# ViT tower: rescheduling of the weight splits, the mask constants and the last attention units, with new small PSUM bank assignments

A Trainium2 kernel in raw Bass, reviewed for correctness before it was run.

## The reference

~~~python
import numpy as np
import jax
import jax.numpy as jnp
def _softmax(x, axis=-1):
    return jax.nn.softmax(x, axis=axis)
def _gelu(x):
    return jax.nn.gelu(x, approximate=True)
def _silu(x):
    return jax.nn.silu(x)
def _sigmoid(x):
    return jax.nn.sigmoid(x)
def _layernorm(x, axis=-1, eps=1e-05):
    m = jnp.mean(x, axis=axis, keepdims=True)
    v = jnp.var(x, axis=axis, keepdims=True)
    return (x - m) / jnp.sqrt(v + eps)
def _scatter_add(tgt, idx, src, axis=0):
    return tgt.at[idx].add(src)
def _segment_sum(src, seg, n):
    return jax.ops.segment_sum(src, seg, n)
kernel_name = 'mk_vit_tower_d1_tok_img768_r4_dde462'
def setup_inputs(seed: int=0):
    np.random.seed(seed)
    _w = jnp.asarray
    def _rec_inputs():
        import jax
        import jax.numpy as jnp
        _rk = jax.random.key(seed)
        x = -0.00040386 + 0.999972 * jax.random.normal(jax.random.fold_in(_rk, 1), (2, 3, 64, 64), jnp.float32)
        return x
    x = _rec_inputs()
    def _L0_tok_setup():
        import jax, jax.numpy as jnp
        import numpy as np
        PATCH = 4
        SHIFT = PATCH // 2
        EMBED = 192
        PATCH_DIM = 3 * 3 * PATCH * PATCH
        key = jax.random.key(seed)
        k1, k2 = jax.random.split(key)
        x = jax.random.normal(k1, (64, 3, 64, 64), dtype=jnp.float32)
        ln_gamma = jnp.ones((PATCH_DIM,), dtype=jnp.float32)
        ln_beta = jnp.zeros((PATCH_DIM,), dtype=jnp.float32)
        W = jax.random.normal(k2, (PATCH_DIM, EMBED), dtype=jnp.float32) * 0.02
        b = jnp.zeros((EMBED,), dtype=jnp.float32)
        return {'x': x, 'ln_gamma': ln_gamma, 'ln_beta': ln_beta, 'W': W, 'b': b}
    _L0_tok_all = _L0_tok_setup()
    _L0_tok_in = {k: v for k, v in _L0_tok_all.items() if k in ('ln_gamma', 'ln_beta', 'W', 'b')}
    del _L0_tok_all
    def _L0_attn_setup():
        import jax, jax.numpy as jnp
        import numpy as np
        B, S, D, H = (8, 256, 192, 12)
        HS = D // H
        key = jax.random.key(seed)
        k1, k2, k3 = jax.random.split(key, 3)
        x = jax.random.normal(k1, (B, S, D), dtype=jnp.float32)
        W_attn = jax.random.normal(k2, (D, 3 * H * HS), dtype=jnp.float32) * 0.02
        b_attn = jnp.zeros((3 * H * HS,), dtype=jnp.float32)
        W_proj = jax.random.normal(k3, (H * HS, D), dtype=jnp.float32) * 0.02
        b_proj = jnp.zeros((D,), dtype=jnp.float32)
        return {'x': x, 'W_attn': W_attn, 'b_attn': b_attn, 'W_proj': W_proj, 'b_proj': b_proj}
    _L0_attn_all = _L0_attn_setup()
    _L0_attn_in = {k: v for k, v in _L0_attn_all.items() if k in ('W_attn', 'b_attn', 'W_proj', 'b_proj')}
    del _L0_attn_all
    def _L0_ffn_setup():
        import jax, jax.numpy as jnp
        import numpy as np
        DIM = 192
        HIDDEN = 192
        NUM_EXPERTS = 4
        B, S = (16, 512)
        key = jax.random.key(seed)
        ks = jax.random.split(key, 7)
        sd = 1.0 / np.sqrt(DIM)
        sh = 1.0 / np.sqrt(HIDDEN)
        return {'x': jax.random.normal(ks[0], (B, S, DIM), dtype=jnp.float32), 'router_w': jax.random.uniform(ks[1], (DIM, NUM_EXPERTS), jnp.float32, -sd, sd), 'router_b': jax.random.uniform(ks[2], (NUM_EXPERTS,), jnp.float32, -sd, sd), 'w1': jax.random.uniform(ks[3], (NUM_EXPERTS, DIM, HIDDEN), jnp.float32, -sd, sd), 'b1': jax.random.uniform(ks[4], (NUM_EXPERTS, HIDDEN), jnp.float32, -sd, sd), 'w2': jax.random.uniform(ks[5], (NUM_EXPERTS, HIDDEN, DIM), jnp.float32, -sd, sd), 'b2': jax.random.uniform(ks[6], (NUM_EXPERTS, DIM), jnp.float32, -sd, sd)}
    _L0_ffn_all = _L0_ffn_setup()
    _L0_ffn_in = {k: v for k, v in _L0_ffn_all.items() if k in ('router_w', 'router_b', 'w1', 'b1', 'w2', 'b2')}
    del _L0_ffn_all
    return {'x': x, 'L0_tok_ln_gamma': _L0_tok_in['ln_gamma'], 'L0_tok_ln_beta': _L0_tok_in['ln_beta'], 'L0_tok_W': _L0_tok_in['W'], 'L0_tok_b': _L0_tok_in['b'], 'L0_attn_W_attn': _L0_attn_in['W_attn'], 'L0_attn_b_attn': _L0_attn_in['b_attn'], 'L0_attn_W_proj': _L0_attn_in['W_proj'], 'L0_attn_b_proj': _L0_attn_in['b_proj'], 'L0_ffn_router_w': _L0_ffn_in['router_w'], 'L0_ffn_router_b': _L0_ffn_in['router_b'], 'L0_ffn_w1': _L0_ffn_in['w1'], 'L0_ffn_b1': _L0_ffn_in['b1'], 'L0_ffn_w2': _L0_ffn_in['w2'], 'L0_ffn_b2': _L0_ffn_in['b2']}
def reference(x, L0_tok_ln_gamma, L0_tok_ln_beta, L0_tok_W, L0_tok_b, L0_attn_W_attn, L0_attn_b_attn, L0_attn_W_proj, L0_attn_b_proj, L0_ffn_router_w, L0_ffn_router_b, L0_ffn_w1, L0_ffn_b1, L0_ffn_w2, L0_ffn_b2):
    import jax
    import jax.numpy as jnp
    def _L0_tok_ref(x, ln_gamma, ln_beta, W, b):
        import jax, jax.numpy as jnp
        import numpy as np
        PATCH = 4
        SHIFT = PATCH // 2
        EMBED = 192
        PATCH_DIM = 3 * 3 * PATCH * PATCH
        s = SHIFT
        p = PATCH
        xp = jnp.pad(x, ((0, 0), (0, 0), (s, s), (s, s)))
        x_up = xp[..., :-2 * s, s:-s]
        x_left = xp[..., s:-s, :-2 * s]
        out = jnp.concatenate([x, x_up, x_left], axis=1)
        B, C, H, Wd = out.shape
        h, w = (H // p, Wd // p)
        out = out.reshape(B, C, h, p, w, p).transpose(0, 2, 4, 3, 5, 1).reshape(B, h * w, p * p * C)
        mu = jnp.mean(out, axis=-1, keepdims=True)
        var = jnp.var(out, axis=-1, keepdims=True)
        out = (out - mu) * jax.lax.rsqrt(var + 1e-05) * ln_gamma + ln_beta
        return out @ W + b
    def _L0_attn_ref(x, W_attn, b_attn, W_proj, b_proj):
        import jax, jax.numpy as jnp
        import numpy as np
        B, S, D, H = (8, 256, 192, 12)
        HS = D // H
        b, s, d = x.shape
        qkv = (x @ W_attn + b_attn).reshape(b, s, 3, H, HS)
        q, k, v = (qkv[:, :, 0], qkv[:, :, 1], qkv[:, :, 2])
        scale = jnp.sqrt(jnp.asarray(HS, dtype=x.dtype))
        scores = jnp.einsum('bqhd,bkhd->bhqk', q, k) / scale
        causal = jnp.tril(jnp.ones((s, s), dtype=bool))
        scores = jnp.where(causal, scores, -jnp.inf)
        attn = jax.nn.softmax(scores, axis=-1)
        out = jnp.einsum('bhqk,bkhd->bqhd', attn, v).reshape(b, s, H * HS)
        return out @ W_proj + b_proj
    def _L0_ffn_ref(x, router_w, router_b, w1, b1, w2, b2):
        import jax, jax.numpy as jnp
        import numpy as np
        DIM = 192
        HIDDEN = 192
        NUM_EXPERTS = 4
        B, S = (16, 512)
        logits = jnp.einsum('bsd,de->bse', x, router_w) + router_b
        probs = jax.nn.softmax(logits, axis=-1)
        idx = jnp.argmax(probs, axis=-1)
        dispatch = jax.nn.one_hot(idx, NUM_EXPERTS, dtype=x.dtype)
        h = jnp.einsum('bsd,edh->besh', x, w1) + b1[None, :, None, :]
        h = jax.nn.gelu(h, approximate=False)
        y = jnp.einsum('besh,ehd->besd', h, w2) + b2[None, :, None, :]
        out = jnp.einsum('besd,bse->bsd', y, dispatch)
        out = out + x
        return out
    h = _L0_tok_ref(x, L0_tok_ln_gamma, L0_tok_ln_beta, L0_tok_W, L0_tok_b)
    h = h + _L0_attn_ref(_layernorm(h, axis=-1), L0_attn_W_attn, L0_attn_b_attn, L0_attn_W_proj, L0_attn_b_proj)
    h = h + _L0_ffn_ref(_layernorm(h, axis=-1), L0_ffn_router_w, L0_ffn_router_b, L0_ffn_w1, L0_ffn_b1, L0_ffn_w2, L0_ffn_b2)
    return h
_drawn_inputs = setup_inputs
def setup_inputs(seed=0):
    import zlib
    import numpy as np
    out = dict(_drawn_inputs(seed))
    spreads = {'L0_tok_ln_gamma': (1.0, 0.2),
     'L0_tok_ln_beta': (0.0, 0.1),
     'L0_tok_b': (0.0, 0.1),
     'L0_attn_b_attn': (0.0, 0.1),
     'L0_attn_b_proj': (0.0, 0.1)}
    factors = {'L0_ffn_b1': 4.78}
    for name, (base, spread) in spreads.items():
        noise = np.random.default_rng([zlib.crc32(name.encode()), seed]).standard_normal(out[name].shape)
        drawn = base * np.exp(spread * noise) if base else spread * noise
        out[name] = jnp.asarray(drawn.astype(out[name].dtype))
    for name, factor in factors.items():
        out[name] = (out[name] * factor).astype(out[name].dtype)
    return out
~~~

## The kernel before

This version passed the check below.

Parts that the change does not touch are left out, as marked.

~~~python
import concourse.bass as bass
from concourse import mybir
from contextlib import ExitStack
def vit_tower(nc, x, tok_gamma, tok_beta, tok_w, tok_b, w_attn, b_attn, w_proj, b_proj,
              router_w, router_b, w1, b1, w2, b2, out):
    fp32 = mybir.dt.float32
    fp32r = mybir.dt.float32r
    bf16 = mybir.dt.bfloat16
    ALU = mybir.AluOpType
    ACT = mybir.ActivationFunctionType
    AX = mybir.AxisListType
    P = 128
    B, C, IMG, _ = x.shape
    PATCH = 4
    SHIFT = PATCH // 2
    G = IMG // PATCH
    ROWS = C * PATCH
    KINDS = 3
    FK = ROWS * PATCH
    F = KINDS * FK
    FB = F - P
    D = tok_w.shape[1]
    DB = D - P
    S = G * G
    TPB = S // P
    NT = B * TPB
    TOK = B * S
    H = 12
    HS = D // H
    HG = 4
    NG = H // HG
    UNITS = B * NG
    PAIRS = H // 2
    SLOT = 4 * HS
    NE, HID = router_w.shape[1], w1.shape[2]
    NH = NE * HID
    HC = NH // P
    TOK_EPS = 1e-5
    EPS = 1e-5
    SCALE = float(HS) ** -0.5
    MASKED = -1e30
    START = (36,)
    FILL = {"tok_t": (0, 2, 0, 0), "tok": (0, 13, 0, 0), "x2_t": (0, 2)}
    STEADY = {("max_t", 0): (("pv", 0), 4),
              ("qkv", 3): (("pv", 0), 4)}
    OFF = float(2 ** 30)
    ctx = ExitStack()
    with ctx:
        def sb(name, shape, dt=fp32):
            return ctx.enter_context(nc.sbuf_tensor(name, shape, dt))
        def sem(name):
            return ctx.enter_context(nc.semaphore(name))
# ... lines 53 to 63 left out
        qkvw_lo = sb("qkvw_lo", [P, 2, 3 * D], fp32r)
        rw = sb("rw", [P, 3, NE])
        rw_hi = sb("rw_hi", [P, 3, NE], fp32r)
        rw_lo = sb("rw_lo", [P, 2, NE], fp32r)
        w1_sb = sb("w1_sb", [P, 3, NH])
        w1_hi = sb("w1_hi", [P, 3, NH], fp32r)
        w1_lo = sb("w1_lo", [P, 2, NH], fp32r)
        NB1, NB2 = 3 * D // DB, NH // DB
        bias_in = sb("bias_in", [DB, NB1 + NB2 + 1])
        bias_parts = sb("bias_parts", [DB, 2, NB1 + NB2 + 1], fp32r)
        qkv_bias = sb("qkv_bias", [2, 3 * D], fp32r)
        r_bias = sb("r_bias", [2, NE], fp32r)
        projw = sb("projw", [P, NG, TPB, D])
        projb = sb("projb", [P, D])
        w2_sb = sb("w2_sb", [P, HC, D])
        b2_sb = sb("b2_sb", [NE, D])
        b2_hi = sb("b2_hi", [NE, D], fp32r)
        b2_lo = sb("b2_lo", [NE, D], fp32r)
        ident = sb("ident", [P, P])
# ... lines 83 to 101 left out
        ft_b = sb("ft_b", [FB + 1, TOK])
        h = sb("h", [P, NT, D])
        halves = sb("halves", [P, 2, 2 * H, 4, HS], fp32r)
        qk_t = sb("qk_t", [P, NG, 4, TOK], fp32r)
        v_aug = sb("v_aug", [P, NT, 2 * H + 1, HS])
        neg_max = sb("neg_max", [P, 2, TPB, HG])
        max_parts = sb("max_parts", [P, 2, TPB, 2, 2, SLOT], fp32r)
        probs = sb("probs", [P, 2, HG * (S + P)])
        recip = sb("recip", [P, 2, P])
        ctx_t = sb("ctx_t", [P, B, NG, P])
        best = sb("best", [P, NT])
        tie = sb("tie", [P, NT, NE])
        onehot = sb("onehot", [P, NT, NE])
        onehot_t = sb("onehot_t", [NE, TOK], fp32r)
        others_t = sb("others_t", [NE + 2, TOK], fp32r)
        hidden = sb("hidden", [P, B, HC, S])
        skip = sb("skip", [P, NT, D])
        result = sb("result", [P, NT, D])
        big = [ctx.enter_context(nc.psum_tensor(f"big{i}", [P, 3 * 512], fp32)) for i in range(2)]
        small = [ctx.enter_context(nc.psum_tensor(f"small{i}", [P, 512], fp32)) for i in range(2)]
        ORDER = []
        ORDER += [(stage, int(n)) for stage, n in (use.split() for use in (
            "tok_t 0, tok_t 1, tok 0, tok 1, split 0, x2_t 0, x2_t 1, tok_t 2, tok_t 3, qkv 0, qkv 1, low 0, tok 2, tok 3, v 0, low 1,"
            "v 1, xn 1, turn 0, turn 1, split 1,"
            "scores 0, x2_t 2, x2_t 3, qkv 2, low 2, v 2, max_t 0, weights 0, scores 1, expo 0, qkv 3, low 3, v 3, max_t 1, turn 2, scores 2, turn 3, pv 0, max_t 2, expo 1,"
            "scores 3, expo 2, pv 1, max_t 3, scores 4, expo 3, pv 2, max_t 4, scores 5, expo 4,"
            "proj 0, pv 3, max_t 5, norm 0, split 2, expo 5, pv 4, x3_t 0, pv 5, route 0, hidden 0, proj 1, more 0,"
            "onehot_t 0, more 1, mask 0, mask 1, mask 2, norm 1, split 3, y 0, x3_t 1, y 1, route 1, hidden 1, onehot_t 1,"
            "more 2, mask 3, mask 4, more 3, mask 5, y 2, y 3").split(","))]
        BIG = [use for use in ORDER if use[0] in ("qkv", "turn", "scores", "expo", "x3_t", "hidden")]
        def small_bank(use):
            if use[0] in ("tok_t", "tok", "x2_t", "y"):
                return use[1] % 2
            return int(use[0] == "pv" and use[1] < UNITS - 1 or use in (("route", 0), ("onehot_t", 0)))
        SMALL = [[use for use in ORDER if use not in BIG and use[0] not in ("v", "low", "xn", "split", "weights", "norm", "more", "mask") and small_bank(use) == w]
                 for w in range(2)]
        def big_use(what):
            n = BIG.index(what)
            return n % 2, n // 2
        def small_use(what):
            w = 0 if what in SMALL[0] else 1
            return w, SMALL[w].index(what)
        img_in, up_in, zero_in = sem("img_in"), sem("up_in"), sem("zero_in")
        first_in = sem("first_in")
        pad_done = sem("pad_done")
        patches_done = sem("patches_done")
        tokens_in = [sem(f"tokens_in{t}") for t in range(NT)]
        tokw_in, qkvw_in, projw_in, rw_in = sem("tokw_in"), sem("qkvw_in"), sem("projw_in"), sem("rw_in")
        projb_in, h_biased = sem("projb_in"), sem("h_biased")
        w1_in, w2_in = sem("w1_in"), sem("w2_in")
        gb_in = sem("gb_in")
        consts = sem("consts")
        idents = sem("idents")
        ones_set = sem("ones_set")
        ftb_full, ftb_done = sem("ftb_full"), sem("ftb_done")
        stats_done, aggr_done = sem("stats_done"), sem("aggr_done")
        dve_step = sem("dve_step")
        pool_step = sem("pool_step")
# ... lines 160 to 164 left out
        turn_full = sem("turn_full")
        turned = [sem(f"turned{g}") for g in range(NG)]
        max_split = sem("max_split")
        maxt_done = sem("maxt_done")
# ... lines 169 to 176 left out
        qkvw_hi_done, qkvw_lo_done = sem("qkvw_hi_done"), sem("qkvw_lo_done")
        weights_hi, weights_lo = sem("weights_hi"), sem("weights_lo")
        bias_loaded, bias_split, bias_rows, hid_set = (sem(n) for n in ("bias_loaded", "bias_split", "bias_rows", "hid_set"))
        bias_zero, bias_hi, hid_b1 = sem("bias_zero"), sem("bias_hi"), sem("hid_b1")
# ... lines 181 to 192 left out
        def cols(t):
            return slice(P * t, P * t + P)
        def regroup(queue, t):
            i0 = B * (G // TPB) * (t % TPB) + t // TPB
# ... lines 197 to 205 left out
        def _(sp):
# ... lines 207 to 227 left out
            sp.dma_start(w2_sb[:], w2.rearrange("e n d -> (e n) d").rearrange("(c p) d -> p c d", p=P))\
                .then_inc(w2_in, 16)
            sp.dma_start(b2_sb[:], b2).then_inc(w2_in, 16)
            sp.wait_ge(proj_zero, 1)
            heads = w_proj.rearrange("(g j d) n -> j d g n", g=NG, j=HG)
# ... lines 233 to 245 left out
        def _(pool):
            step = [0]
            def link(ins):
                step[0] += 1
                ins.then_inc(pool_step, 1)
                pool.wait_ge(pool_step, step[0])
            link(nc.gpsimd.memset(ident[:], 0.0))
            link(nc.gpsimd.affine_select(out=ident[:], in_=ident[:], compare_op=ALU.not_equal, fill=1.0,
# ... lines 254 to 261 left out
            nc.gpsimd.memset(bias_in[:], 0.0).then_inc(bias_zero, 1)
            pool.wait_ge(bias_zero, 1)
            with nc.allow_non_contiguous_dma(reason="small vectors"):
                pool.dma_start(bias_in[:, 0:NB1], b_attn.rearrange("(p c) -> p c", c=NB1)).then_inc(bias_loaded, 16)
                pool.dma_start(bias_in[:, NB1:NB1 + NB2],
                               b1.rearrange("e n -> (e n)").rearrange("(p c) -> p c", c=NB2)).then_inc(bias_loaded, 16)
                pool.dma_start(bias_in[0:NE, NB1 + NB2:], router_b.rearrange("(p c) -> p c", c=1))\
                    .then_inc(bias_loaded, 16)
            pool.wait_ge(patches_done, 4)
            regroup(pool, 3)
            n_rstd = [0]
            def rstds(b):
                n_rstd[0] += 1
                pool.wait_ge(var_done, n_rstd[0])
                s = slice(TPB * b, TPB * b + TPB)
                nc.gpsimd.tensor_tensor(rstd[:, s], var_eps[:, s], minus_half[:], ALU.pow).then_inc(rstd_done, 1)
            def causal(u):
                pool.wait_ge(exp_done, u + 1)
                on = probs[:, u % 2, 0:HG * S].rearrange("p (g q) -> p g q", g=HG)[:, :, 0:P]
                off = probs[:, u % 2, HG * S:].rearrange("p (g q) -> p g q", g=HG)
# ... lines 282 to 285 left out
            def skips(b):
                pool.wait_ge(xn_done, 2 * NT + TPB * b + TPB)
                s = slice(TPB * b, TPB * b + TPB)
                nc.gpsimd.tensor_tensor(skip[:, s, :], h[:, s, :], xn[:, s, 0:D], ALU.add)\
                    .then_inc(skip_done, 1)
            def low_halves(lo, w, hi, c):
                return nc.gpsimd.tensor_tensor(lo[:, c, :], w[:, c, :], hi[:, c, :].bitcast(fp32), ALU.subtract)
            rstds(0)
            rstds(1)
            plain = halves[:].bitcast(fp32)
            nc.gpsimd.memset(plain[:, :, 0:H, 0, :], 0.0).then_inc(slots_set, 1)
            nc.gpsimd.memset(plain[:, :, H:2 * H, 0, 2:HS], 0.0).then_inc(slots_set, 1)
            nc.gpsimd.memset(plain[:, :, H:2 * H, 0, 0:2], 1.0).then_inc(slots_set, 1)
            for stage, n in ORDER:
                if stage == "expo":
                    causal(n)
                if stage == "tok" and n % TPB == TPB - 1:
                    rstds(n // TPB)
                    if n > TPB:
                        nc.gpsimd.memset(projw[:], 0.0).then_inc(proj_zero, 1)
                    if n < TPB:
                        pool.wait_ge(qkvw_hi_done, 1)
                        low_halves(qkvw_lo, qkvw, qkvw_hi, 0).then_inc(qkvw_lo_done, 1)
                if stage == "qkv" and n == 0:
                    nc.gpsimd.memset(max_parts[:].bitcast(fp32), 0.0).then_inc(consts, 1)
                    link(nc.gpsimd.memset(expert_rows[:], 0.0))
                    ev = expert_rows[:].rearrange("e (f n) -> e f n", f=NE)
                    nc.gpsimd.affine_select(out=ev, in_=ev, compare_op=ALU.not_equal, fill=OFF, base=0,
                                            pattern=[[-1, NE], [0, HID]], channel_multiplier=1).then_inc(consts, 1)
                    for e in range(NE):
                        link(nc.gpsimd.memset(first_wins[:, :, e:e + 1], float(NE - e)))
                if stage == "weights":
                    pool.wait_ge(projb_in, 16)
                    for b in range(B):
                        pool.wait_ge(xn_done, NT + TPB * b + TPB)
                        s = slice(TPB * b, TPB * b + TPB)
                        nc.gpsimd.tensor_tensor(h[:, s, :], h[:, s, :], projb[:].unsqueeze(1).to_broadcast([P, TPB, D]),
                                                ALU.add).then_inc(h_biased, 1)
                    pool.wait_ge(weights_hi, 5)
                    for lo, w, hi in ((rw_lo, rw, rw_hi), (w1_lo, w1_sb, w1_hi)):
                        for c in range(2):
                            low_halves(lo, w, hi, c).then_inc(weights_lo, 1)
                    nc.gpsimd.tensor_tensor(b2_lo[:], b2_sb[:], b2_hi[:].bitcast(fp32), ALU.subtract)\
                        .then_inc(weights_lo, 1)
                if stage == "proj":
                    rstds(n)
                    skips(n)
        @block.scalar
        def _(act):
            def affine_in(n, vec):
                planes = vec.rearrange("(q c a) -> c q a", c=F // 16, a=1)
                with nc.allow_non_contiguous_dma(reason="a small vector"):
                    act.dma_start(gb_a[:, n:n + 1], planes[0:P // 16]).then_inc(gb_in, 16)
                    act.dma_start(gb_b[0:FB, n:n + 1], planes[P // 16:]).then_inc(gb_in, 16)
            for b in range(B):
                rows = x[b, :, SHIFT:IMG - SHIFT, :].rearrange("c (i r) w -> i c (r w)", r=PATCH)
                act.dma_start(img_up[B + b:B * G:B, :, :].rearrange("i (c r) w -> i c (r w)", c=C),
                              rows).then_inc(up_in, 16)
            affine_in(0, tok_gamma)
            act.wait_ge(patches_done, 4)
            regroup(act, 1)
            affine_in(1, tok_beta)
            act.wait_ge(warm_set, 1)
            nc.scalar.activation(first_act[:], warm[:, 0:1], ACT.Identity)
            def small_in(what):
                w, n = small_use(what)
                act.wait_ge(small_full[w], n + 1)
                return w
            def tok_turned(t):
                w = small_in(("tok_t", t))
                nc.scalar.activation(ft_a[:, cols(t)], small[w][:, 0:P], ACT.Identity, bias=gb_a[:, 1:2],
                                     scale=gb_a[:, 0:1]).then_inc(ft_done, 1)
            def turned_copy(t):
                w = small_in(("x2_t", t))
                nc.scalar.activation(xt[:, :, cols(t)], small[w][:, 0:3 * P].rearrange("p (c q) -> p c q", c=3),
                                     ACT.Copy).then_inc(x2t_done, 1)
            def x_high(n):
                for t in range(TPB * (n % B), TPB * (n % B) + TPB):
                    act.wait_ge(xn_done, NT * (1 + n // B) + t + 1)
                    nc.scalar.activation(xs[:, t, 0, :], xn[:, t, :], ACT.Copy).then_inc(xhi_done, 1)
            def split_high(t):
                a, n = big_use(("qkv", t))
                act.wait_ge(qk_full, t + 1)
                if t >= 2:
                    a2, n2 = big_use(("turn", t - 2))
                    act.wait_ge(big_full[a2], n2 + 1)
                q = big[a][:, 0:D].rearrange("p (n d) -> p n d", n=H)
                k = big[a][:, D:2 * D].rearrange("p (n d) -> p n d", n=H)
                nc.scalar.activation(halves[:, t % 2, 0:H, 1:3, :], q.unsqueeze(2).to_broadcast([P, H, 2, HS]),
                                     ACT.Copy).then_inc(hi_done, 1)
                nc.scalar.activation(halves[:, t % 2, H:2 * H, 1:4:2, :],
                                     k.unsqueeze(2).to_broadcast([P, H, 2, HS]), ACT.Copy).then_inc(hi_done, 1)
            def values_in(t):
                a, n = big_use(("qkv", t))
                act.wait_ge(big_full[a], n + 1)
                v = big[a][:, 512:512 + D].rearrange("p (n d) -> p n d", n=H)
                nc.scalar.activation(v_aug[:, t, 1:2 * H:2, :], v, ACT.Copy).then_inc(v_done, 1)
            def turned_halves(t):
                a, m = big_use(("turn", t))
                for g in (0, 2):
                    if g == 0:
                        act.wait_ge(turn_full, 2 * t + 1)
                    else:
                        act.wait_ge(big_full[a], m + 1)
                    nc.scalar.activation(qk_t[:, g, :, cols(t)],
                                         big[a][:, 512 * g:512 * g + 512].rearrange("p (n q) -> p n q", n=4),
                                         ACT.Copy).then_inc(turned[g], 1)
            def max_rows(u):
                w = small_in(("max_t", u))
                b, g = u // NG, u % NG
                for r0 in (0, SLOT):
                    nc.scalar.activation(qk_t[r0:r0 + 2, g, 0:2, S * b:S * b + S],
                                         small[w][r0:r0 + 2, :].rearrange("p (n q) -> p n q", n=2),
                                         ACT.Copy).then_inc(maxt_done, 1)
            def exps(u):
                a, n = big_use(("expo", u))
                act.wait_ge(big_full[a], n + 1)
                if u >= 2:
                    w, m = small_use(("pv", u - 2))
                    act.wait_ge(small_full[w], m + 1)
                nc.scalar.activation(probs[:, u % 2, :], big[a][:, :], ACT.Exp, scale=SCALE).then_inc(exp_done, 1)
            def gelu(n):
                b, c = n // (HC // 2), n % (HC // 2) * 2
                a, _ = big_use(("hidden", b))
                act.wait_ge(hidden_full, n + 1)
                nc.scalar.activation(hidden[:, b, c:c + 2, :],
                                     big[a][:, S * c:S * (c + 2)].rearrange("p (c q) -> p c q", c=2),
                                     ACT.Gelu).then_inc(hidden_done, 1)
            def qkvw_high(c):
                nc.scalar.activation(qkvw_hi[:, c, :], qkvw[:, c, :], ACT.Copy).then_inc(qkvw_hi_done, 1)
            act.wait_ge(gb_in, 16 * 4)
            act.wait_ge(ones_set, 2)
            for stage, n in ORDER:
                if stage == "tok_t":
                    tok_turned(n)
                if (stage, n) == ("tok_t", 1):
                    act.wait_ge(qkvw_in, 16 * 4)
                    qkvw_high(0)
                    qkvw_high(1)
                if stage == "weights":
                    act.wait_ge(rw_in, 16 * 4)
                    nc.scalar.activation(rw_hi[:], rw[:], ACT.Copy).then_inc(weights_hi, 1)
                    act.wait_ge(w2_in, 16 * 2)
                    nc.scalar.activation(b2_hi[:], b2_sb[:], ACT.Copy).then_inc(weights_hi, 1)
                    act.wait_ge(w1_in, 16 * 4)
                    for c in range(3):
                        nc.scalar.activation(w1_hi[:, c, :], w1_sb[:, c, :], ACT.Copy).then_inc(weights_hi, 1)
                if stage == "split":
                    x_high(n)
                if (stage, n) == ("split", 0):
                    qkvw_high(2)
                if stage == "tok" and n >= TPB:
                    w = small_in(("tok", n))
                    act.wait_ge(stats_done, NT + n + 1)
                    nc.scalar.activation(h[:, n, :], small[w][:, 0:D], ACT.Copy).then_inc(h_in, 1)
                if stage == "x2_t":
                    turned_copy(n)
                if stage == "qkv":
                    split_high(n)
                if stage == "v":
                    values_in(n)
                if stage == "turn":
                    turned_halves(n)
                if stage == "max_t":
                    max_rows(n)
                if stage == "expo":
                    exps(n)
                if stage == "x3_t":
                    a, m = big_use(("x3_t", n))
                    act.wait_ge(big_full[a], m + 1)
                    for i in range(TPB):
                        nc.scalar.activation(xt[:, :, cols(TPB * n + i)],
                                             big[a][:, 512 * i:512 * i + 3 * P].rearrange("p (c q) -> p c q", c=3),
                                             ACT.Copy).then_inc(x3t_done, 1)
                if stage == "mask":
                    gelu(n)
        @block.vector
        def _(dve):
# ... lines 464 to 468 left out
            def small_in(what):
                w, n = small_use(what)
                dve.wait_ge(small_full[w], n + 1)
                return w
            def big_in(what):
                a, n = big_use(what)
                dve.wait_ge(big_full[a], n + 1)
                return a
            nc.vector.memset(warm[:], 0.0).then_inc(warm_set, 1)
            nc.vector.memset(first_up[:, :, 0:SHIFT, :], 0.0).then_inc(zero_in, 1)
# ... lines 479 to 482 left out
            def patch_view(k, j0=0):
                return patches[:, j0:G, FK * k:FK * k + FK].rearrange("p j (r c) -> p j r c", c=PATCH)
            dve.wait_ge(img_in, 16 * B)
            nc.vector.tensor_copy(patch_view(0), img[:].rearrange("p r (j c) -> p j r c", c=PATCH))\
# ... lines 487 to 527 left out
            def maxima(u):
# ... lines 529 to 542 left out
                link(nc.vector.tensor_copy(high, whole))
                nc.vector.tensor_tensor(low, whole, high.bitcast(fp32), ALU.subtract).then_inc(max_split, 1)
            def context(u):
                w = small_in(("pv", u))
# ... lines 547 to 550 left out
            def attention_out(b):
# ... lines 552 to 557 left out
                for t in (TPB * b, TPB * b + 1):
                    nc.vector.bn_stats(stats[:, t, :], h[:, t, :]).then_inc(stats_done, 1)
            def route(b):
                w = small_in(("route", b))
                s = slice(TPB * b, TPB * b + TPB)
# ... lines 563 to 571 left out
            def onehot_rows(b):
                w = small_in(("onehot_t", b))
                s = slice(S * b, S * b + S)
                dve.wait_ge(others_set, 1)
                nc.vector.tensor_scalar(others_t[0:NE, s], small[w][0:NE, 0:S], 1.0, None,
                                        ALU.subtract).then_inc(onehott_done, 1)
                nc.vector.tensor_copy(onehot_t[:, s], small[w][0:NE, 0:S]).then_inc(onehott_done, 1)
            def last_sum(t):
                w = small_in(("y", t))
# ... lines 581 to 603 left out
            for stage, n in ORDER:
                if stage == "tok":
                    w = small_in(("tok", n))
                    nc.vector.bn_stats(stats[:, n, :], small[w][:, 0:D]).then_inc(stats_done, 1)
                if stage == "proj":
                    attention_out(n)
                if stage == "tok" and n % TPB == TPB - 1:
                    variances(n // TPB, EPS)
                    if n < TPB:
                        for t in (n - 1, n):
                            w, _ = small_use(("tok", t))
                            nc.vector.tensor_copy(h[:, t, :], small[w][:, 0:D]).then_inc(h_in, 1)
                        dve.wait_ge(h_in, n + 1)
                        normalise(h, 0, D)
                if stage == "xn":
                    dve.wait_ge(h_in, TPB * (n + 1))
                    normalise(h, n, D)
                if stage == "proj":
                    variances(n, EPS)
                if stage == "tok_t":
                    tok_turned(n)
                if (stage, n) == ("tok_t", 1):
                    normalise(tokens, 1, F)
                if stage == "norm":
                    normalise(h, n, D)
                if stage == "split":
                    for t in range(TPB * (n % B), TPB * (n % B) + TPB):
                        dve.wait_ge(xhi_done, NT * (n // B) + t + 1)
                        nc.vector.tensor_tensor(xs[:, t, 1, :], xn[:, t, :], xs[:, t, 0, :].bitcast(fp32),
                                                ALU.subtract).then_inc(xlo_done, 1)
                    if n == 0:
                        dve.wait_ge(qkvw_hi_done, 2)
                        nc.vector.tensor_tensor(qkvw_lo[:, 1, :], qkvw[:, 1, :], qkvw_hi[:, 1, :].bitcast(fp32),
                                                ALU.subtract).then_inc(qkvw_lo_rest, 1)
                if (stage, n) == ("turn", 3):
                    nc.vector.memset(others_t[:].bitcast(fp32), 1.0).then_inc(others_set, 1)
                    dve.wait_ge(consts, 4)
                    nc.vector.tensor_copy(hid_rows[:], expert_rows[:]).then_inc(hid_set, 1)
                if stage == "low":
                    split_low(n)
                if stage == "turn":
                    turned_halves(n)
                if stage == "scores":
                    if n == 0:
                        dve.wait_ge(consts, 4)
                    maxima(n)
                if stage == "pv":
                    context(n)
                if stage == "route":
                    route(n)
                if stage == "onehot_t":
                    onehot_rows(n)
                if stage == "y":
                    last_sum(n)
        @block.tensor
        def _(pe):
            def read_by(what):
                stage, n = what
                return {
                    "tok_t": (ft_done, n + 1), "tok": (h_in, n + 1), "x2_t": (x2t_done, n + 1),
                    "qkv": (lo_done, 2 * n + 2), "turn": (turned[0], n + 1),
                    "scores": (max_done, 2 * n + 2), "max_t": (maxt_done, 2 * n + 2),
                    "expo": (exp_done, n + 1), "pv": (pv_out, n + 1),
                    "proj": (h_out, n + 1),
                    "x3_t": (x3t_done, 2 * n + 2), "route": (logit_in, n + 1),
                    "onehot_t": (onehott_done, 2 * n + 2), "hidden": (hidden_done, HC // 2 * (n + 1)),
                    "y": (result_done, n + 1),
                }[stage]
            def ready(what):
                w, n = small_use(what)
                if n:
                    pe.wait_ge(*read_by(SMALL[w][n - 1]))
                return w
            def big_ready(what):
                a, n = big_use(what)
                if n:
                    last = BIG[2 * (n - 1) + a]
                    pe.wait_ge(*read_by(last))
                    if last[0] == "qkv":
                        pe.wait_ge(v_done, last[1] + 1)
                    if last[0] == "turn":
                        pe.wait_ge(turned[1], last[1] + 1)
                        pe.wait_ge(turned[2], last[1] + 1)
                return a
            def mm(o, l, r, start=True, stop=True, **k):
                return nc.tensor.matmul(o, l, r, start=start, stop=stop, **k)
            def turn_tokens(t):
                w = ready(("tok_t", t))
# ... lines 692 to 696 left out
            def turn_rows(o, t):
                rows = xs[:, t, :, :].rearrange("p s d -> p (s d)")
                for c in range(3):
                    last = nc.tensor.transpose(o[:, P * c:P * c + P].bitcast(fp32r), rows[:, P * c:P * c + P],
                                               ident_r[:])
                return last
            def products(c0, c1, w_hi, w_lo):
                return [(k, w[:, k, c0:c1]) for k, w in ((0, w_hi), (1, w_hi), (2, w_hi), (0, w_lo), (1, w_lo))]
            def rows_out(what, xa, xb, wa, wb, width):
                w = ready(what)
                t = what[1]
                mm(small[w][:, 0:width], xa[:, cols(t)], wa, stop=False)
                mm(small[w][:, 0:width], xb[:, cols(t)], wb, start=False).then_inc(small_full[w], 1)
            def qkv(t, o, c0, c1):
                a, _ = big_use(("qkv", t))
                mm(big[a][:, o:o + c1 - c0], ones_r[:], qkv_bias[:, c0:c1], stop=False)
# ... lines 713 to 732 left out
            def qk(hd, which, b, c0, c1):
                r = SLOT * (hd % 2)
                return qk_t[r:r + SLOT, hd // HG, 2 * which + hd % HG // 2, S * b + c0:S * b + c1]
            def scores(u):
                a = big_ready(("scores", u))
                b, g = u // NG, u % NG
# ... lines 739 to 797 left out
            def project(b):
                w = ready(("proj", b))
                pe.wait_ge(pv_out, NG * (b + 1))
                for g in range(NG):
                    last = mm(small[w][:, 0:TPB * D], ctx_t[:, b, g, :],
# ... lines 803 to 839 left out
            for stage, n in ORDER:
                if (stage, n) in STEADY:
                    use, count = STEADY[stage, n]
                    w = ready(use)
                    for i in range(count):
                        mm(small[w][:, :], warm[:, 0:P], warm[:])
# ... lines 846 to 849 left out
                if stage == "tok":
# ... lines 851 to 854 left out
                    keep_warm(FILL["tok"][n])
                if stage == "x2_t":
                    w = ready(("x2_t", n))
                    pe.wait_ge(xlo_done, n + 1)
                    turn_rows(small[w], n).then_inc(small_full[w], 1)
                    if n < TPB:
                        keep_warm(FILL["x2_t"][n])
                if stage == "qkv":
                    pe.wait_ge(qkvw_hi_done, 3)
                    pe.wait_ge(bias_rows, 16 * 4)
                    big_ready(("qkv", n))
                    if n == 1:
                        pe.wait_ge(ftb_done, NT)
                    pe.wait_ge(x2t_done, n + 1)
                    qkv(n, 0, 0, 2 * D).then_inc(qk_full, 1)
                if stage == "v":
                    a, _ = big_use(("qkv", n))
                    qkv(n, 512, 2 * D, 3 * D).then_inc(big_full[a], 1)
                if stage == "turn":
                    turn_halves(n)
                if stage == "scores":
                    pe.wait_ge(consts, 4)
                    pe.wait_ge(ones_set, 3)
                    scores(n)
                if stage == "max_t":
                    max_rows(n)
                if stage == "expo":
                    shifted_scores(n)
                if stage == "pv":
                    values(n)
                if stage == "proj":
                    pe.wait_ge(projw_in, 16 * TPB * HG)
                    project(n)
                if stage == "x3_t":
                    a = big_ready(("x3_t", n))
                    pe.wait_ge(xlo_done, NT + TPB * (n + 1))
                    turn_rows(big[a], TPB * n)
                    turn_rows(big[a][:, 512:], TPB * n + 1).then_inc(big_full[a], 1)
                if stage == "route":
                    w = ready(("route", n))
                    pe.wait_ge(weights_lo, 2)
                    pe.wait_ge(x3t_done, 2 * n + 2)
                    for i in range(TPB):
                        o = small[w][:, NE * i:NE * i + NE]
                        mm(o, ones_r[:], r_bias[:], stop=False)
                        for j, (k, rws) in enumerate(products(0, NE, rw_hi, rw_lo)):
                            last = mm(o, xt[:, k, cols(TPB * n + i)], rws, start=False, stop=(j == 4))
                    last.then_inc(small_full[w], 1)
                if stage == "onehot_t":
                    w = ready(("onehot_t", n))
                    pe.wait_ge(onehot_done, n + 1)
                    for i in range(TPB):
                        last = nc.tensor.transpose(small[w][0:NE, P * i:P * i + P], onehot[:, TPB * n + i, :],
                                                   ident[:])
                    last.then_inc(small_full[w], 1)
                if stage == "hidden":
                    pe.wait_ge(weights_lo, 4)
                    big_ready(("hidden", n))
                    pe.wait_ge(x3t_done, 2 * n + 2)
                    hidden_in(n, (0, 1))
                if stage == "more":
                    c = 2 + 2 * (n % 2)
                    hidden_in(n // 2, (c, c + 1))
                if stage == "mask":
                    pe.wait_ge(hid_b1, 16 * 2)
                    mask_experts(n)
                if stage == "y":
                    pe.wait_ge(w2_in, 16 * 2)
                    pe.wait_ge(weights_lo, 5)
                    experts_out(n)
_INS = ['x', 'L0_tok_ln_gamma', 'L0_tok_ln_beta', 'L0_tok_W', 'L0_tok_b', 'L0_attn_W_attn', 'L0_attn_b_attn',
        'L0_attn_W_proj', 'L0_attn_b_proj', 'L0_ffn_router_w', 'L0_ffn_router_b', 'L0_ffn_w1', 'L0_ffn_b1',
        'L0_ffn_w2', 'L0_ffn_b2']
def kernel(**inputs):
    import numpy as _np
    import concourse.bacc as _bacc
    from concourse import mybir as _mybir
    from concourse.bass_utils import run_bass_kernel_spmd as _run
    nc = _bacc.Bacc("TRN2", target_bir_lowering=False, num_devices=1)
    arrays, args = {}, []
    for name in _INS:
        a = _np.ascontiguousarray(inputs[name])
        arrays[f"in_{name}_dram"] = a
        args.append(nc.dram_tensor(f"in_{name}_dram", a.shape, _mybir.dt.from_np(a.dtype), kind="ExternalInput").ap())
    out = nc.dram_tensor("out_dram", (2, 256, 192), _mybir.dt.float32, kind="ExternalOutput").ap()
    vit_tower(nc, *args, out)
    r = _run(nc, [arrays], core_ids=[0])
    return r.results[0]["out_dram"]
~~~

## The change

The change smooths the middle of the schedule. The hi/lo splitting of the router and expert weights is cut into three `weights` stages, placed between the exponentials of later attention units instead of in one block before `scores 1`. The change smooths the middle of the schedule: `pv 3` moves behind the first image's projection and normalisation, and `max_t 5` and `pv 3` trade small PSUM banks. The setup of `others_t` and `hid_rows` moves from `turn 3` to `expo 5`, where VectorE should have room, and TensorE's waits before `hidden` are raised to match the new order of increments.

~~~diff
--- before.py
+++ after.py
@@ -122,18 +122,19 @@
         ORDER = []
         ORDER += [(stage, int(n)) for stage, n in (use.split() for use in (
             "tok_t 0, tok_t 1, tok 0, tok 1, split 0, x2_t 0, x2_t 1, tok_t 2, tok_t 3, qkv 0, qkv 1, low 0, tok 2, tok 3, v 0, low 1,"
             "v 1, xn 1, turn 0, turn 1, split 1,"
-            "scores 0, x2_t 2, x2_t 3, qkv 2, low 2, v 2, max_t 0, weights 0, scores 1, expo 0, qkv 3, low 3, v 3, max_t 1, turn 2, scores 2, turn 3, pv 0, max_t 2, expo 1,"
-            "scores 3, expo 2, pv 1, max_t 3, scores 4, expo 3, pv 2, max_t 4, scores 5, expo 4,"
-            "proj 0, pv 3, max_t 5, norm 0, split 2, expo 5, pv 4, x3_t 0, pv 5, route 0, hidden 0, proj 1, more 0,"
+            "scores 0, x2_t 2, x2_t 3, qkv 2, low 2, v 2, max_t 0, scores 1, expo 0, qkv 3, low 3, v 3, max_t 1, turn 2, scores 2, turn 3, pv 0, max_t 2, expo 1, weights 0,"
+            "scores 3, expo 2, weights 1, pv 1, max_t 3, scores 4, expo 3, weights 2, pv 2, max_t 4, scores 5, expo 4,"
+            "proj 0, max_t 5, norm 0, split 2, pv 3, expo 5, pv 4, x3_t 0, pv 5, route 0, hidden 0, proj 1, more 0,"
             "onehot_t 0, more 1, mask 0, mask 1, mask 2, norm 1, split 3, y 0, x3_t 1, y 1, route 1, hidden 1, onehot_t 1,"
             "more 2, mask 3, mask 4, more 3, mask 5, y 2, y 3").split(","))]
         BIG = [use for use in ORDER if use[0] in ("qkv", "turn", "scores", "expo", "x3_t", "hidden")]
         def small_bank(use):
             if use[0] in ("tok_t", "tok", "x2_t", "y"):
                 return use[1] % 2
-            return int(use[0] == "pv" and use[1] < UNITS - 1 or use in (("route", 0), ("onehot_t", 0)))
+            return int(use[0] == "pv" and use[1] not in (NG, UNITS - 1) or
+                       use in (("max_t", UNITS - 1), ("route", 0), ("onehot_t", 0)))
         SMALL = [[use for use in ORDER if use not in BIG and use[0] not in ("v", "low", "xn", "split", "weights", "norm", "more", "mask") and small_bank(use) == w]
                  for w in range(2)]
         def big_use(what):
             n = BIG.index(what)
@@ -313,21 +314,23 @@
                     nc.gpsimd.affine_select(out=ev, in_=ev, compare_op=ALU.not_equal, fill=OFF, base=0,
                                             pattern=[[-1, NE], [0, HID]], channel_multiplier=1).then_inc(consts, 1)
                     for e in range(NE):
                         link(nc.gpsimd.memset(first_wins[:, :, e:e + 1], float(NE - e)))
-                if stage == "weights":
+                if (stage, n) == ("weights", 0):
                     pool.wait_ge(projb_in, 16)
                     for b in range(B):
                         pool.wait_ge(xn_done, NT + TPB * b + TPB)
                         s = slice(TPB * b, TPB * b + TPB)
                         nc.gpsimd.tensor_tensor(h[:, s, :], h[:, s, :], projb[:].unsqueeze(1).to_broadcast([P, TPB, D]),
                                                 ALU.add).then_inc(h_biased, 1)
-                    pool.wait_ge(weights_hi, 5)
-                    for lo, w, hi in ((rw_lo, rw, rw_hi), (w1_lo, w1_sb, w1_hi)):
-                        for c in range(2):
-                            low_halves(lo, w, hi, c).then_inc(weights_lo, 1)
+                    pool.wait_ge(weights_hi, 2)
+                    for c in range(2):
+                        low_halves(rw_lo, rw, rw_hi, c).then_inc(weights_lo, 1)
                     nc.gpsimd.tensor_tensor(b2_lo[:], b2_sb[:], b2_hi[:].bitcast(fp32), ALU.subtract)\
                         .then_inc(weights_lo, 1)
+                if stage == "weights" and n < 2:
+                    pool.wait_ge(weights_hi, 3 + n)
+                    low_halves(w1_lo, w1_sb, w1_hi, n).then_inc(weights_lo, 1)
                 if stage == "proj":
                     rstds(n)
                     skips(n)
         @block.scalar
@@ -422,15 +425,15 @@
                     act.wait_ge(qkvw_in, 16 * 4)
                     qkvw_high(0)
                     qkvw_high(1)
                 if stage == "weights":
-                    act.wait_ge(rw_in, 16 * 4)
-                    nc.scalar.activation(rw_hi[:], rw[:], ACT.Copy).then_inc(weights_hi, 1)
-                    act.wait_ge(w2_in, 16 * 2)
-                    nc.scalar.activation(b2_hi[:], b2_sb[:], ACT.Copy).then_inc(weights_hi, 1)
-                    act.wait_ge(w1_in, 16 * 4)
-                    for c in range(3):
-                        nc.scalar.activation(w1_hi[:, c, :], w1_sb[:, c, :], ACT.Copy).then_inc(weights_hi, 1)
+                    if n == 0:
+                        act.wait_ge(rw_in, 16 * 4)
+                        nc.scalar.activation(rw_hi[:], rw[:], ACT.Copy).then_inc(weights_hi, 1)
+                        act.wait_ge(w2_in, 16 * 2)
+                        nc.scalar.activation(b2_hi[:], b2_sb[:], ACT.Copy).then_inc(weights_hi, 1)
+                        act.wait_ge(w1_in, 16 * 4)
+                    nc.scalar.activation(w1_hi[:, n, :], w1_sb[:, n, :], ACT.Copy).then_inc(weights_hi, 1)
                 if stage == "split":
                     x_high(n)
                 if (stage, n) == ("split", 0):
                     qkvw_high(2)
@@ -634,9 +637,9 @@
                     if n == 0:
                         dve.wait_ge(qkvw_hi_done, 2)
                         nc.vector.tensor_tensor(qkvw_lo[:, 1, :], qkvw[:, 1, :], qkvw_hi[:, 1, :].bitcast(fp32),
                                                 ALU.subtract).then_inc(qkvw_lo_rest, 1)
-                if (stage, n) == ("turn", 3):
+                if (stage, n) == ("expo", UNITS - 1):
                     nc.vector.memset(others_t[:].bitcast(fp32), 1.0).then_inc(others_set, 1)
                     dve.wait_ge(consts, 4)
                     nc.vector.tensor_copy(hid_rows[:], expert_rows[:]).then_inc(hid_set, 1)
                 if stage == "low":
@@ -907,9 +910,10 @@
                         last = nc.tensor.transpose(small[w][0:NE, P * i:P * i + P], onehot[:, TPB * n + i, :],
                                                    ident[:])
                     last.then_inc(small_full[w], 1)
                 if stage == "hidden":
-                    pe.wait_ge(weights_lo, 4)
+                    pe.wait_ge(weights_hi, 5)
+                    pe.wait_ge(weights_lo, 5)
                     big_ready(("hidden", n))
                     pe.wait_ge(x3t_done, 2 * n + 2)
                     hidden_in(n, (0, 1))
                 if stage == "more":
~~~

## The check

The check is the build for the chip, then a run in the instruction-level simulator with its race detector on. The run must end, and the outputs must be finite and agree with the reference within bounds. The ways it can end:

A. it passes
B. a data race: two accesses to the same memory (SBUF, PSUM or DRAM) that nothing orders, a PSUM bank conflict among them
C. a semaphore race: a wait that different increments can meet, or an increment or clear that is not ordered with a wait and can change what the wait sees
D. deadlock or hang: instructions wait on each other for ever, whether the build finds the cycle, the simulator stops, or the run times out
E. NaN or inf turns up in an output or on the way
F. wrong values: finite, but they differ from the reference by more than the check allows
G. a read of memory that was never written or still holds another tile's data, or an access out of bounds
H. the build refuses the kernel: no space, an operand or instruction that the hardware rules do not allow, or a check of the builder such as low-precision accumulation
I. the chip stops the program with an error

## The review, before the run

**Small PSUM banks.** `small_bank` now puts `pv 3` and `pv 5` in bank 0 and `max_t 5` in bank 1. From the new `ORDER`:
- Bank 0 ends max_t 4 (index 10), proj 0 (11), pv 3 (12), pv 5 (13), proj 1, y 0, route 1, onehot_t 1, y 2.
- Bank 1 runs x2_t 3 (5), pv 0–2 (6–8), max_t 5 (9), pv 4 (10), route 0 (11), onehot_t 0, y 1, y 3.

Each list keeps its length, and every visible wait gets its index from `small_use`. The write-after-read waits come from `read_by(SMALL[w][n - 1])`:
- pv 3 waits `h_out` ≥ 1.
- pv 5 waits `pv_out` ≥ 4.
- max_t 5 waits `pv_out` ≥ 3.
- pv 4 waits `maxt_done` ≥ 12.
- route 0 waits `pv_out` ≥ 5.

Each names the engine that reads the previous use, so no bank conflict follows. The big-bank sequence is unchanged, because `weights` is not in `BIG`.

**probs reuse.** `exps(5)` overwrites `probs[:, 1]` after `small_use(("pv", 3))`, now `small_full[0]` ≥ 13. TensorE reaches pv 3 before expo 5, so the wait can be met and still protects the buffer.

**Deadlock around proj 0.**
- TensorE: proj 0, max_t 5, pv 3, expo 5, pv 4.
- VectorE: context(2), maxima(5), attention_out(0), norm 0, split 2, context(3), the constants, context(4).
- ScalarE: exps(4), max_rows(5), x_high(2), exps(5).
- GpSimd: causal(4), rstds, skips(0), causal(5).

pv 3 needs only `h_out` and unit 3's masked probabilities. `x_high(2)` needs norm 0, which needs proj 0 and rstds. Every edge points backwards, so there is no cycle.

**weights_hi.** ScalarE increments it for rw_hi (1), b2_hi (2), w1_hi chunk 0 (3), chunk 1 (4) and chunk 2 (5). GpSimd waits 2, then `3 + n` for n = 0, 1, which are the right copies. The `w1_in` wait at n = 0 covers the later chunks in program order, and reaches GpSimd through `weights_hi`.

**weights_lo.** The order is now rw_lo ×2 (1, 2), b2_lo (3), w1_lo 0 (4), w1_lo 1 (5). Route waits 2, which is enough. `hidden` must change because b2_lo moved ahead, and it does: `pe.wait_ge(weights_lo, 5)`. w1_hi chunk 2 no longer precedes any `weights_lo` increment, and the added `pe.wait_ge(weights_hi, 5)` covers it. `y` still waits 5. Each semaphore has one incrementing engine.

**h_biased.** The adds come later on GpSimd but keep their `xn_done` waits. GpSimd reaches them after causal(1), well before proj 0, and nothing they wait for depends on proj 0.

**Constants.** `onehot_rows` waits `others_set`, and the VectorE copy waits `consts` ≥ 4. TensorE's mask stage waits `hid_b1` ≥ 32. `expo 5` precedes every use.

**Least trusted place: the omitted tail of the SP queue.** The `hid_b1` DMAs must follow `hid_set`, which VectorE now signals after attention_out(0). That in turn needs `projw_in` and probably `projb_in`. If SP waited on `hid_set` before issuing those loads, the kernel would hang, although the old order could run. The visible code sets `heads` directly after `sp.wait_ge(proj_zero, 1)`, which suggests the projection loads come immediately. The w2 and b2 loads visibly precede that point. This order is inferred, not shown.

**Numerics, shapes, initialisation.** The operands and arithmetic are the same. max_t 5 reads `small[w][r0:r0+2, :]`, and it reads the same region in bank 0 for the other units. pv has already run in both banks. By the Trainium skill's PSUM page, a first matmul clears written bits over the whole bank and the quadrants it touches, so the previous occupant does not matter if the hidden helpers start their groups properly.

Chances: A 84, B 4, C 2, D 6, E 1, F 1, G 1, H 1, I 0.

Forecast: A

## The result

The version passed the check.

## Which parts matter

Each of these was run through the same check:

- the change without its part at lines 324 to 330 (from `pool.wait_ge(weights_hi, 5)`) of the kernel before: passed the check
- the change without its part at lines 426 to 432 (from `act.wait_ge(rw_in, 16 * 4)`) of the kernel before: failed with a data race ("RaceCondition: Single-core race (core 0) / WRITE(rw_hi) without proper synchronization with prior op READ(rw_hi) which is Pool instruction #41, but this WRITE is only synchronized with Pool instructions through #36. / Prior Instruction I-168 :  PL TensorTensor wait:S[weights_hi]>=2 out=[dt.float32r@rw_lo_set:[[8, 128], [1, 4]]] in=[dt.float32@rw_set:[[12, 128], [1, 4]], dt.float32@rw_hi_set:[[12, 128], [1, 4]]] op=AluOpType.subtract  update:S[weights_lo]++1")
- the change without its part at lines 638 to 911 (from `if (stage, n) == ("turn", 3):`) of the kernel before: passed the check

## Why

The full change passes, so its waits are sufficient for this check. The three part-removed runs show which of the removed parts the check needs.

**ScalarE split, needed.** Without the ScalarE part, the old body runs on all three `weights` trips, so `rw_hi`, `b2_hi` and all three chunks of `w1_hi` are written again each time. GpSimd still reads `rw_hi` at `weights 0`, and ScalarE has no wait on that read. The run failed with "WRITE(rw_hi) without proper synchronization with prior op READ(rw_hi)". In the change, `if n == 0:` keeps those two copies single, and each trip writes one chunk of `w1_hi`, `w1_hi[:, n, :]`.

**GpSimd counts.** `weights_hi` counts rw_hi 1, b2_hi 2, then w1_hi chunks 3, 4 and 5. `pool.wait_ge(weights_hi, 2)` covers the router and b2 reads. `pool.wait_ge(weights_hi, 3 + n)` covers chunk n. A slip to `2 + n` would leave each chunk read one increment early (not run).

The run that kept the old block from `pool.wait_ge(weights_hi, 5)` passed. GpSimd then stalls at `weights 0` until ScalarE has finished `weights 2`. That does not hang: `exps(3)` waits for pv 1, and `causal(0)` and `causal(1)` precede `weights 0` in GpSimd's order. The finer split passes too, in the full change, but the check does not require it.

**TensorE waits at `hidden`.** `weights_lo` now counts rw_lo 1 and 2, b2_lo 3, w1_lo 4 and 5. The old `weights_lo` wait of 4 does not by itself cover the second w1_lo chunk or `w1_hi` chunks 1 and 2. Yet the run that removed this part, together with the `expo 5` move, passed.

The likely reason is order through other semaphores:
- `x3t_done`, which `hidden` waits on, is incremented by ScalarE after `weights 2` in its program order.
- The masks that pv 3 to pv 5 need come from GpSimd after `weights 1`; `causal(2)`, for pv 2, still comes before it.

The tool's phrase "only synchronized with Pool instructions through #36" fits a detector that counts earlier instructions of an engine as covered. The lines that carry the mask semaphore are left out, so this path is inferred. The new waits state the order directly.

**Constants.** The memset of `others_t` and the copy into `hid_rows` pass at `turn 3` and at `expo 5`. The users wait on `others_set` and, at the mask stage, `hid_b1`. The pass shows that the SP queue does not hang on the later `hid_set`.

**Small banks.** The lists are derived from `ORDER`, and the waits from `read_by(SMALL[w][n - 1])`. pv 3 follows proj 0 in bank 0 and waits `h_out` ≥ 1. max_t 5 follows pv 2 in bank 1 and waits `pv_out` ≥ 3. pv 4 follows max_t 5 and waits `maxt_done` ≥ 12. `exps(5)` finds pv 3 again through `small_use(("pv", u - 2))`, so its protection of `probs` moves with the bank. A hard-coded bank number for pv 3 or max_t 5 would have gone stale (not run).

**No cycle.** pv 3 comes after max_t 5 on TensorE and needs `h_out` from `attention_out(0)`. On VectorE that comes before `context(3)`. Nothing on the path to `h_out` needs pv 3.

**Not settled.** The new order and bank map were not run apart from the rest. The narrowing of the GpSimd guard to `("weights", 0)` was not removed in any of the runs shown. Without it the bias `projb` would be added to `h` three times (not run). The two pieces in the last removed part were only removed together.

## On a chip

The simulator pass leaves open any speed gained by the new order; it was not measured on a chip. The PSUM page of the Trainium skill says written bits carry over from the previous kernel, so an accumulation group should open with a clearing first matmul; several of the matmul helpers are left out here, so this cannot be checked in full.

## The review in hindsight

The forecast of a pass was right. What decided it was the count of `weights_hi` and `weights_lo` against each wait, together with the bank lists, which match the new `ORDER`, and the walk around proj 0.

One step claimed too much: "`hidden` must change because b2_lo moved ahead". The run without that part passed with the old wait of 4. The review did not ask whether another wait already ordered the accesses. The very next waits at `hidden` include `pe.wait_ge(x3t_done, 2 * n + 2)`, which ScalarE signals after `weights 2`. Following GpSimd's program order to the masks used by pv 3 to pv 5 would have suggested the same for the second w1_lo chunk. The new waits are sound, but the check passed without them when they were removed together with the move of the constants.

The place it trusted least, the SP queue's tail, depended on lines that are left out. The pass shows no hang there. It listed the ScalarE increments correctly but did not point out that the `n == 0` guard is what keeps `rw_hi` from being rewritten under GpSimd's read, the one part shown to be needed.

## What to carry to other kernels

When one stage is cut into several trips, check that every write meant to happen once is still guarded. The run without the ScalarE guard became a write-after-read race on `rw_hi`. Recount each semaphore in the new order, but before calling a wait necessary, look for other waits and engine program order that may already imply it. That bears on whether the simulator's check needs the wait; it is not by itself a reason to drop the wait. Bank indices and waits computed from the schedule list move with a reordering, and here they did so safely.
